# A change to a kernel

A Trainium2 kernel in raw Bass. Each change is traced through the code before it is run; then its result is given, and at the end why.

## The inputs

From the reference program:

~~~python
kernel_name = 'mk_early_fusion_embed_d1_tok_img256_r4_73974f'
~~~

The reference program's inputs, by name, type and shape:

~~~text
x: float32 [64, 64, 64, 3]
x_txt: int32 [64, 77]
L0_tok_fc0_w: float32 [3, 32]
L0_tok_fc0_b: float32 [32]
L0_tok_ln0_g: float32 [32]
L0_tok_ln0_b: float32 [32]
L0_tok_w1r: float32 [4, 32, 32, 12, 12]
L0_tok_w1i: float32 [4, 32, 32, 12, 12]
L0_tok_w2r: float32 [4, 32, 32, 12, 12]
L0_tok_w2i: float32 [4, 32, 32, 12, 12]
L0_tok_conv_w: float32 [4, 32, 32]
L0_tok_conv_b: float32 [4, 32]
L0_tok_ln_g: float32 [4, 32]
L0_tok_ln_b: float32 [4, 32]
L0_tok_fc1_w: float32 [32, 128]
L0_tok_fc1_b: float32 [128]
L0_tok_fc2_w: float32 [128, 64]
L0_tok_fc2_b: float32 [64]
L0_tok_fc3_w: float32 [64, 1]
L0_tok_fc3_b: float32 [1]
L0_txt_token_emb: float32 [8000, 64]
L0_txt_instr_emb: float32 [1024, 64]
L0_txt_arg_emb: float32 [1024, 64]
L0_txt_gamma: float32 [64]
L0_txt_beta: float32 [64]
L0_attn_W_qkv: float32 [192, 64]
L0_attn_W_proj: float32 [64, 64]
L0_attn_b_proj: float32 [64]
L0_attn_temperature: float32 [1]
L0_ffn_route_id: int32 [64]
L0_ffn_Wi: float32 [128, 64]
L0_ffn_bi: float32 [128]
L0_ffn_Wr: float32 [2, 16, 128, 128]
L0_ffn_br: float32 [2, 16, 128]
L0_ffn_Ws: float32 [2, 1, 128, 128]
L0_ffn_bs: float32 [2, 1, 128]
L0_ffn_Wo: float32 [64, 128]
L0_ffn_bo: float32 [64]
~~~

## The kernel

This version passes the check below. Parts that the changes do not touch are left out, as marked.

~~~python
import numpy as np
import concourse.bass as bass
from concourse import mybir
from contextlib import ExitStack, nullcontext
F32 = mybir.dt.float32
I32 = mybir.dt.int32
ALU = mybir.AluOpType
ACT = mybir.ActivationFunctionType
AX = mybir.AxisListType
IMGS, Y, X, C = 64, 64, 64, 32
PAIRS = IMGS // 2
KX, KYH = 12, 12
KY = 2 * KYH
MODES = KYH * KX
LAYERS = 4
CH = C // 2
STEM = 0
COUPLES = PAIRS // 2
TRIG = 2 * KX
EPS = 1e-5
# ... lines 21 to 27 stand in the diff
def at_least(eng, sem, value):
    if isinstance(value, int) and value <= 0:
        return
    eng.wait_ge(sem, value)
def waits_apart(eng, passed):
    eng.sem_inc(passed, 1)
def couple(step, i, per, pairs=2):
    for p in range(pairs):
        for j in range(per):
            step(i, p, j)
def each_step(eng, step, drain, per):
    couple(step, 0, per)
    couple(step, 1, per)
    with eng.Fori(2, COUPLES - 1) as i:
        couple(step, i, per)
    couple(step, COUPLES - 1, per)
    couple(step, COUPLES, per, drain)
def behind(i, p, j, lag, per):
    n, j = divmod(per * p + j - lag, per)
    i, p = i + n // 2, n % 2
    if isinstance(i, int) and not 0 <= i < COUPLES:
        return None
    return i, p, j
def token_network(nc, t, tokens):
    with ExitStack() as ctx:
# ... lines 53 to 57 left out
        g_dram = nc.dram_tensor("g_scratch", [KY, 2, IMGS, 2, 6 * CH * 2], F32).ap()
        wsb = sb("wsb", [128, MODES, 2, C])
# ... lines 60 to 73 left out
        sums, root, inv, step = ([sb(f"{n}{h}", [128, 2, 16]) for h in range(2)] for n in ("sums", "root", "inv", "step"))
# ... lines 75 to 85 left out
        a1 = sb("a1", [128, 4, 512])
        a2 = [sb(f"a2{k}", [128, 2, 512]) for k in range(2)]
        a2h = [a2, [sb(f"a2h{k}", [128, 2, 512]) for k in range(2)]]
        hst = [wsb[:, 16 * p:16 * p + 16].rearrange("p m s c -> p (m s c)") for p in range(2)]
        ident = sb("ident", [128, 128])
        d1 = sb("d1", [128, 2, 2 * KX, 2])
        cy = sb("cy", [128, KY])
        gbx = sb("gbx", [128, LAYERS, 2, C])
# ... lines 94 to 97 left out
        cw = sb("cw", [128, LAYERS, 2 * C])
        cwm = sb("cwm", [128, LAYERS, 2])
        cwl = sb("cwl", [128, 2 * C])
        cb = sb("cb", [64, LAYERS, C])
        cbm = sb("cbm", [64, LAYERS])
# ... lines 103 to 118 left out
        fc3b = sb("fc3b", [128, 1])
        state = sb("state", [128, TXT], I32)
        idx = sb("idx", [128, 3, TH], I32)
        emb = sb("emb", [128, TH, 64])
        txt_gb = sb("txt_gb", [128, 2, 64])
        tstat = sb("tstat", [128, TH])
        tmhalf = sb("tmhalf", [128, TH])
        PAD = 64
# ... lines 127 to 137 stand in the diff
        def main_ps(s, h, u):
            return ps[:, u if is_last(s) else 2 * h + u, :]
        def quad_ps(h):
            return ps[:, h, 0:128]
        t_mid, t_last = ps[:, 4, :], ps[:, 2, :]
        z_mid, z_last = [ps[:, 5 + c, :] for c in range(2)], [ps[:, 6 + c, 0:128] for c in range(2)]
        x_ps = ps[:, 6, 0:2 * MODES]
        a_ps = ps[:, 7, 0:8 * TRIG * 2]
# ... lines 146 to 152 left out
        passed = sem("passed")
# ... lines 154 to 191 left out
        mix_ready = sem("mix_ready")
# ... lines 193 to 205 left out
        idx_ready = sem("idx_ready")
        gathered = sem("gathered")
        tnorm = sem("tnorm")
        trstd_ready = sem("trstd_ready")
        txt_out = sem("txt_out")
        block = ctx.enter_context(nc.Block())
        loads = [(wgram, t["fc0g"]), (pick, t["pick"]), (f0x, t["fc0x"]), (cb, t["conv_b"]), (cw, t["conv_w"]), (gbx, t["gbx"]), (lnp, t["lnp"]), (stem_gb, t["stem_gb"]),
                 (ident, t["ident"]), (d1, t["d1"]), (cy, t["cy"])]
# ... lines 214 to 220 stand in the diff
            return s * PAIRS + g
        def where(i, p, h, lag):
            c = behind(i, p, h, lag, 2)
            return c and (2 * c[0] + c[1], c[2])
        def stored(eng, s, e):
            at_least(eng, g_out[e % ROWBUFS], 32 * (KY // 2 // ROWBUFS * (s - 1) + e // ROWBUFS))
        def by_group(bank):
            return bank.rearrange("i (a s g c) -> i g s a c", s=2, g=2, c=CH)
        def load_rows(eng, b, g, c):
            src = g_dram[:, c, bass.ds(2 * g, 2)].rearrange("k m b n -> k (m b n)")
            eng.dma_start(gin[64 * c:64 * c + KY].rearrange("k m s a c -> k (m s a c)"), src).then_inc(gt_in[b], 16)
            for n in range(2):
                eng.dma_start(gin[64 * c + 32:64 * c + 32 + KY, :, n].rearrange("k m a c -> k m (a c)"),
                              src.rearrange("k (m s n) -> k m s n", m=4, s=2)[:, :, 1 - n]).then_inc(gt_in[b], 16)
        def store_rows(eng, s, e, j):
            for b in range(2):
                eng.wait_ge(gs_ready[b], KY // 2 * (s - 1) + e + 1)
            waits_apart(eng, passed)
# ... lines 239 to 241 left out
        def all_stored(eng, s):
            for n in range(ROWBUFS):
                eng.wait_ge(g_out[n], 32 * (KY // 2 // ROWBUFS) * s)
            waits_apart(eng, passed)
# ... lines 246 to 252 left out
        def _(sp):
            for dst, src in loads:
                sp.dma_start(dst[:], src[:]).then_inc(const_in, 16)
# ... lines 256 to 267 left out
            for dst, src in late_loads:
                sp.dma_start(dst[:], src[:]).then_inc(late_in, 16)
            for dst, name in ((state[:], "state"), (pos, "pos"), (txt_gb[:], "txt_gb")):
                sp.dma_start(dst, t[name]).then_inc(txt_in, 16)
            sp.wait_ge(zeroed, 1)
            def load_w(s, i):
                if not (isinstance(i, int) and i == 0 and isinstance(s, int) and s == 0):
                    sp.wait_ge(w_cent, s * COUPLES + i)
                    waits_apart(sp, passed)
# ... lines 277 to 280 left out
            def store_h(s, g, h):
                sp.wait_ge(hc_ready, 4 * rank(s, g) + 2 * h + 2)
                waits_apart(sp, passed)
# ... lines 284 to 287 left out
            def stem_step(i, p, h):
                g = 2 * i + p
                if behind(i, p, h, 0, 2):
                    if p == 0 and h == 0:
                        load_w(0, i)
                    if h == 1 and (nxt := behind(i, p, 0, -4, 2)):
                        sp.wait_ge(main_ready, 2 * rank(0, g) + 2)
                        waits_apart(sp, passed)
                        load_x(nxt[0], nxt[1])
                if h == 0 and not (isinstance(i, int) and g == 0) and behind(i, p, h, 0, 2) and (nxt := behind(i, p, h, -2, 2)):
                    sp.wait_ge(norm_ready, 4 * g)
                    waits_apart(sp, passed)
# ... lines 300 to 306 left out
            def between(s, final):
                for h in range(2):
                    sp.wait_ge(h_out[h], 16 * PAIRS * s)
                waits_apart(sp, passed)
# ... lines 311 to 318 left out
                waits_apart(sp, passed)
                load_both(1 if final else 0, 1)
            def layer_pass(s):
                between(s, False)
                def step(i, p, h):
                    g = 2 * i + p
                    if p == 0 and h == 0 and behind(i, p, h, 0, 2):
                        load_w(s, i)
                    if nxt := where(i, p, h, -2):
                        sp.wait_ge(main_ready, 2 * rank(s, g) + h + 1)
                        waits_apart(sp, passed)
                        load_h(0, *nxt)
                    if h == 1 and behind(i, p, h, 0, 2) and (nxt := where(i, p, 0, -4)):
                        sp.wait_ge(gt_ready, rank(s, g) + 1 - PAIRS + 1)
                        waits_apart(sp, passed)
                        load_both(0, nxt[0])
                    if h == 0:
                        for lag in (3, 2):
                            if c := where(i, p, h, lag):
                                store_h(s, *c)
                each_step(sp, step, 2, 2)
            def last_pass(s):
                between(s, True)
                def step(i, p, h):
                    g = 2 * i + p
                    if behind(i, p, h, 0, 2) and (nxt := where(i, p, h, -4)):
                        if h == 0:
                            sp.wait_ge(gt_ready, rank(s, g) + 1 - PAIRS + 1)
                            waits_apart(sp, passed)
                            load_both(p, nxt[0])
                        sp.wait_ge(main_ready, 2 * rank(s, g) + h + 1)
                        waits_apart(sp, passed)
                        load_h(p, *nxt)
                    if h == 0 and (c := behind(i, p, 1, 4, 2)):
                        n = 2 * c[0] + c[1]
                        sp.wait_ge(hst_ready, 2 * n + 2)
                        waits_apart(sp, passed)
                        for m in range(2):
                            for k in range(2):
                                for u in range(2):
                                    row = 32 * (2 * k + u)
                                    sp.dma_start(
                                        tokens[bass.ds(2 * n + m, 1)].rearrange("a y x -> (a y) x")[0:Y]
                                        .rearrange("(e k u v) x -> k u v e x", k=2, u=2, v=2)[k, u],
                                        hst[c[1]][row:row + 2].rearrange("v (e m x) -> v m e x", m=2, x=64)[:, m]
                                        ).then_inc(tok_out[c[1]], 16)
                    if isinstance(i, int) and i == COUPLES - 1 and p == 0 and h == 0:
                        sp.wait_ge(tnorm, TNORM)
                        sp.dma_start(tokens[:, Y:Y + TH, :], emb[0:64]).then_inc(txt_out, 16)
                        sp.dma_start(tokens[:, Y + TH:TOK, :], emb[64:128, 0:TXT - TH]).then_inc(txt_out, 16)
                each_step(sp, step, 2, 2)
# ... lines 370 to 373 left out
            for p in range(2):
                sp.wait_ge(tok_out[p], 128 * COUPLES)
        @block.tensor
        def _(pe):
# ... lines 378 to 406 left out
            def conv(s, b, g, h):
                if is_last(s):
                    pe.wait_ge(h_in[b][h], 16 * ((LAYERS - 1) * PAIRS * (1 - b) + (g - b) // 2 + 1) if isinstance(g, int)
# ... lines 410 to 414 left out
                waits_apart(pe, passed)
# ... lines 416 to 424 left out
            def modes(z, b, k, col):
                for c in range(2):
                    for u in range(2):
                        rows = slice(64 * c, 64 * c + 64)
# ... lines 429 to 432 left out
            def i1(s, g, first, end):
                if first == 0:
                    pe.wait_ge(gt_ready, rank(s, g) - PAIRS + 1)
                    pe.wait_ge(x_ready, PAIRS * s if isinstance(g, int) and g < 3 else rank(s, g) - 2)
                    waits_apart(pe, passed)
# ... lines 438 to 441 left out
            def i1_last(b, g, h, e):
                if h == 0 and e == 0:
                    pe.wait_ge(gt_ready, rank(LAYERS, g) - PAIRS + 1)
                if isinstance(g, int):
                    at_least(pe, zl_ready, 8 * g + 4 * h + 2 * e)
                waits_apart(pe, passed)
# ... lines 448 to 536 left out
            def stem():
                def step(i, p, h):
                    if behind(i, p, h, 0, 2):
                        widen_stem(p, i, h)
                    if p == 1 and h == 1 and behind(i, p, h, 0, 2):
                        at_least(pe, x_ready, 2 * i - 1)
                        waits_apart(pe, passed)
                        keep_awake(xs_ps[:, 0, :], 112, 3)
                    if c := where(i, p, h, 3):
                        channels_out(*c)
                    if h == 1 and (c := behind(i, p, h, 2, 2)):
                        f1_x(c[1], 2 * c[0] + c[1])
                    if c := behind(i, p, h, 2, 2):
                        turn_x(c[1], 2 * c[0] + c[1], h)
                    if h == 0 and (c := where(i, p, h, 3)):
                        f2_x(c[0])
                    if h == 1 and (c := where(i, p, h, 4)):
                        modes_out(c[0])
# ... lines 555 to 614 left out
            def mix(s):
                before = KY // 2 * (s - 1)
                pe.wait_ge(x_ready, PAIRS * s)
                pe.wait_ge(w_cent, COUPLES * s)
                pe.wait_ge(hc_ready, 4 * PAIRS * s)
                waits_apart(pe, passed)
                for e in range(KY // 2):
                    if e >= 4:
                        for b in range(2):
                            pe.wait_ge(gs_ready[b], before + e - 3)
                        waits_apart(pe, passed)
# ... lines 626 to 633 left out
                    last.then_inc(mix_ready, 1)
                pe.wait_ge(gs_ready[0], before + KY // 2 - 3)
                waits_apart(pe, passed)
                keep_awake(ps[:, 0, :], 512, 6)
                for b in range(2):
                    pe.wait_ge(gs_ready[b], KY // 2 * s)
                waits_apart(pe, passed)
            def fc1_rows(g, h, k):
                n = 4 * g + 2 * h + k
                pe.wait_ge(hc_ready, 4 * PAIRS * LAYERS + n + 1)
                at_least(pe, a2_ready, n)
                pe.wait_ge(zl_ready, batches_before(g, h, k))
                for y in range(4):
                    rows = slice(32 * y, 32 * y + 32)
# ... lines 648 to 673 left out
            def last_pass(s):
                def step(i, p, h):
                    g = 2 * i + p
                    heads, c, nxt = where(i, p, h, 2), where(i, p, h, 1), where(i, p, h, -2)
                    for k in range(2):
                        if heads:
                            fc1_rows(*heads, k)
                        if k == 0 and behind(i, p, h, 0, 2):
                            widen(s, p, g, h)
                            conv(s, p, g, h)
                        if k == 1 and (d := where(i, p, h, 3)):
                            fc3_rows(*d)
                        if heads:
                            fc2_rows(*heads, k)
                        if nxt:
                            i1_last(1 - p, *nxt, k)
                        if c:
                            turn_last(*c, k)
                each_step(pe, step, 2, 2)
# ... lines 693 to 706 left out
        def _(act):
            act.wait_ge(const_in, NCONST)
            act.wait_ge(consts_ready, CONSTS)
            def square(s, g, h, u):
# ... lines 711 to 713 left out
                if is_last(s):
                    dst = sql[u][:, :, 0:C, :].rearrange("p v c r -> p v (c r)")
                else:
                    dst = sq[u][:, 0:C, :].rearrange("p (v c) n -> p v (c n)", v=2)
# ... lines 718 to 727 left out
            def hc_copy(s, g, h, k):
# ... lines 729 to 731 left out
                dst = ho[h][:, 4 * k:4 * k + 4].rearrange("p a n -> p (a n)")
# ... lines 733 to 735 left out
                else:
                    nc.scalar.copy(dst, t_mid).then_inc(hc_ready, 1)
# ... lines 738 to 740 left out
            def affine(g, h, k):
                act.wait_ge(t_ready, 4 * rank(LAYERS, g) + 2 * h + k + 1)
# ... lines 743 to 752 left out
            def x_copy(s, g):
                act.wait_ge(x_psr, rank(s, g) + 1)
                dst = xsb[:, :, bass.ds(2 * g, 2)]
                if s is STEM:
                    nc.scalar.activation(dst, xs_ps.rearrange("p m k -> p k m"), ACT.Copy, scale=stem_gb[:, 2:3]).then_inc(x_ready, 1)
                else:
                    nc.scalar.copy(dst, x_ps.rearrange("p (m k) -> p k m", m=2)).then_inc(x_ready, 1)
            def coefficients(s, g, n):
                if n == 0:
                    act.wait_ge(gt_in[0], 96 * (rank(s, g) - PAIRS + 1))
                dst, src = gt[0][:, :, :, n, :], gin[:, :, n].rearrange("k m a c -> k c m a")
                if n == 0:
                    nc.scalar.copy(dst, src)
                else:
                    nc.scalar.activation(dst, src, ACT.Copy, scale=side[:]).then_inc(gt_ready, 1)
# ... lines 768 to 781 left out
                def step(i, p, h):
                    g, out = 2 * i + p, where(i, p, h, 3)
                    if out:
                        hc_copy(STEM, *out, 0)
                    if behind(i, p, h, 0, 2):
                        stem_root(g, h)
                    if out:
                        hc_copy(STEM, *out, 1)
                    if h == 1 and (c := where(i, p, h, 2)):
                        ax_copy(c[0])
                    if c := where(i, p, h, 2):
                        hx_copy(*c)
                    if h == 0 and (c := where(i, p, h, 3)):
                        xk_copy(c[0])
                    if h == 1 and (c := where(i, p, h, 4)):
                        x_copy(STEM, c[0])
# ... lines 798 to 840 left out
            def mix(s):
                for e in range(KY // 2):
                    stored(act, s, e)
                    act.wait_ge(mix_ready, KY // 2 * (s - 1) + e + 1)
# ... lines 845 to 858 left out
            def gelu2(g, h, k):
                act.wait_ge(f2_psr, 4 * g + 2 * h + k + 1)
                at_least(act, f3_psr, 2 * g + h - 1)
                nc.scalar.activation(a2h[h][k][:], f2_ps, ACT.Gelu, bias=fc2b[:]).then_inc(a2_ready, 1)
            def last_pass(s):
                def step(i, p, h):
                    heads, c = where(i, p, h, 2), where(i, p, h, 1)
                    for k in range(2):
                        if heads:
                            gelu1(*heads, k)
                        if k == 0 and behind(i, p, h, 0, 2):
                            square(s, 2 * i + p, h, 0)
                            square(s, 2 * i + p, h, 1)
                        if heads:
                            gelu2(*heads, k)
                        if c:
                            affine(*c, k)
                each_step(act, step, 2, 2)
# ... lines 877 to 886 left out
            conv_weights(LAYERS)
            mix(LAYERS)
            for h in range(2):
                act.wait_ge(h_out[h], 16 * PAIRS * LAYERS)
            last_pass(LAYERS)
        @block.vector
        def _(dve):
            def text_rows():
                n = 0
                def link(*ins):
                    nonlocal n
                    for x in ins:
                        x.then_inc(scan, 1)
                    n += len(ins)
                    dve.wait_ge(scan, n)
                v = nc.vector
                link(*[v.memset(tile, 0.0) for tile in (*add, *top)], v.memset(idx[:], 0), v.memset(tmhalf[:], -0.5))
                dve.wait_ge(txt_in, 48)
                link(v.tensor_scalar(add[0][:, PAD + 1:], state[:, 0:TXT - 1], 5.0, None, ALU.is_equal))
                link(v.tensor_tensor(top[0][:, PAD:], add[0][:, PAD:], pos, ALU.mult))
                b = 0
                for d in (1, 2, 4, 8, 16, 32, 64):
                    link(v.tensor_tensor(add[1 - b][:, PAD:], add[b][:, PAD:], add[b][:, PAD - d:PAD - d + TXT], ALU.add),
                         v.tensor_tensor(top[1 - b][:, PAD:], top[b][:, PAD:], top[b][:, PAD - d:PAD - d + TXT], ALU.max))
                    b = 1 - b
                link(v.tensor_tensor(args, pos, top[b][:, PAD:], ALU.subtract))
                for half in range(2):
                    k, r, w = TH * half, slice(64 * half, 64 * half + 64), TH if half == 0 else TXT - TH
                    for m, src in enumerate((state[r, k:k + w], add[b][r, PAD + k:PAD + k + w], args[r, k:k + w])):
                        v.tensor_copy(idx[r, m, 0:w], src).then_inc(idx_ready, 1)
            def chained(n):
                def link(*ins):
                    nonlocal n
                    for x in ins:
                        x.then_inc(tnorm, 1)
# ... lines 922 to 951 stand in the diff
            small = [(cb[:], cbm[:], [64, LAYERS, C]),
                     (cw[:, 0:LAYERS - 1].rearrange("p l (c v) -> p l v c", v=2), cwm[:, 0:LAYERS - 1], [128, LAYERS - 1, 2, C]),
                     (cw[:, LAYERS - 1].rearrange("p (v c) -> p v c", v=2), cwm[:, LAYERS - 1], [128, 2, C]),
                     (wgram[:], wgm[:], [128, 1 + XCH, C]),
                     (f0x[:].rearrange("p w (a c b) -> p (w a) b c", a=2, b=2), f0xm[:], [128, 4, 2, C])]
            for n, (tile, mean, shape) in enumerate(small):
                nc.vector.tensor_reduce(mean, tile, axis=AX.X, op=ALU.add).then_inc(small_step, 1)
                dve.wait_ge(small_step, 2 * n + 1)
                nc.vector.tensor_scalar(mean, mean, 1.0 / C, None, ALU.mult).then_inc(small_step, 1)
                dve.wait_ge(small_step, 2 * n + 2)
                nc.vector.tensor_tensor(tile, tile, mean.unsqueeze(len(shape) - 1).to_broadcast(shape), ALU.subtract
# ... lines 963 to 965 left out
            nc.vector.tensor_tensor(gprod[:], wgram[:, 1:1 + XCH], wgram[:, 0:1].to_broadcast([128, XCH, C]), ALU.mult
                                    ).then_inc(small_step, 1)
            dve.wait_ge(small_step, steps + 1)
            nc.vector.tensor_reduce(gram[:], gprod[:], axis=AX.X, op=ALU.add).then_inc(small_step, 1)
            dve.wait_ge(small_step, steps + 2)
            nc.vector.tensor_tensor(gram[:], gram[:], pick[:, 32:32 + XCH], ALU.add).then_inc(small_step, 1)
            dve.wait_ge(small_step, steps + 3)
            wide = [128, 2, XCH, 16]
            nc.vector.tensor_tensor(quad[:], gram[:].unsqueeze(1).unsqueeze(3).to_broadcast(wide),
                                    pick[:, 0:32].rearrange("p (u n) -> p u n", u=2).unsqueeze(2).to_broadcast(wide), ALU.mult
# ... lines 976 to 979 left out
            for u in range(2):
                nc.vector.memset(sq[u][:, C:C + 1, :], C * EPS).then_inc(consts_ready, 1)
                nc.vector.memset(sql[u][:, :, C:C + 1, :], C * EPS).then_inc(consts_ready, 1)
            nc.vector.tensor_scalar(stem_gb[:, 3:4], stem_gb[:, 3:4], float(Y * X), None, ALU.mult).then_inc(consts_ready, 1)
            for gain in (gbx[:, :, 0, :], lnp[:, 0:1], stem_gb[:, 0:1], stem_gb[:, 2:3]):
                nc.vector.tensor_scalar(gain, gain, float(np.sqrt(C)), None, ALU.mult).then_inc(consts_ready, 1)
            nc.vector.memset(ps[:, 4:8, :], 0.0).then_inc(consts_ready, 1)
            dve.wait_ge(consts_ready, CONSTS - 1)
            nc.vector.tensor_scalar(cb[:], cb[:], float(Y * X), None, ALU.mult).then_inc(consts_ready, 1)
            dve.wait_ge(consts_ready, CONSTS)
            def reduce(s, g, h, u):
# ... lines 991 to 993 left out
                if is_last(s):
                    dst, src = var[u][:].rearrange("p (v r) -> p v r", v=2), sql[u][:].rearrange("p v c r -> p v r c")
                else:
                    dst, src = var[u][:], sq[u][:].rearrange("p c n -> p n c")
                nc.vector.tensor_reduce(dst, src, axis=AX.X, op=ALU.add).then_inc(var_ready, 1)
            def normalise(s, g, h, u):
# ... lines 1000 to 1009 left out
                nc.vector.tensor_tensor(by_px(zt[h][:, u]), by_px(main_ps(s, h, u)), scale, ALU.mult).then_inc(norm_ready, 1)
            def by_input(tile, h):
                return tile.rearrange("p u k v r -> p u (k v) r")[:, :, :, 8 * h:8 * h + 8]
            def quad_form(i, p, h):
                g = 2 * i + p
                q = 2 * g + h
                if h == 0:
                    dve.wait_ge(xp_in[p], 16 * (i + 1))
                dve.wait_ge(main_ready, q + 1)
                nc.vector.tensor_tensor(prod[h][:].rearrange("p u k (v r) -> p u (k v) r", v=2),
                                        quad_ps(h).rearrange("p (u k r) -> p u k r", u=2, r=8), by_input(xp[p], h), ALU.mult
                                        ).then_inc(prod_ready, 1)
                dve.wait_ge(prod_ready, q + 1)
                at_least(dve, root_ready, q - 1)
                nc.vector.tensor_reduce(sums[h][:], prod[h][:].rearrange("p u k n -> p u n k"), axis=AX.X, op=ALU.add
                                        ).then_inc(var_ready, 1)
                dve.wait_ge(var_ready, 2 * q + 1)
                nc.vector.tensor_scalar(sums[h][:], sums[h][:], C * EPS, None, ALU.max).then_inc(var_ready, 1)
            def stem_scale(g, h):
# ... lines 1029 to 1033 left out
                v.tensor_tensor(step[h][:], inv[h][:], inv[h][:], ALU.mult).then_inc(newton, 1)
                dve.wait_ge(newton, 4 * q + 2)
                v.scalar_tensor_tensor(step[h][:], step[h][:], -0.5, sums[h][:], ALU.mult, ALU.mult).then_inc(newton, 1)
                dve.wait_ge(newton, 4 * q + 3)
                v.scalar_tensor_tensor(inv[h][:], step[h][:], 1.5, inv[h][:], ALU.add, ALU.mult).then_inc(newton, 1)
            def stem_normalise(i, p, h):
# ... lines 1040 to 1044 left out
                for u in range(2):
                    part = (slice(None), u, slice(None), slice(None), slice(8 * h, 8 * h + 8))
                    nc.vector.tensor_tensor(hx[p][part], xp[p][part],
                                            inv[h][:, u].rearrange("p (v r) -> p v r", v=2).unsqueeze(1)
                                            .to_broadcast([128, XCH, 2, 8]), ALU.mult).then_inc(norm_ready, 1)
            def channels(s, which):
                return gbx[:, bass.ds(s, 1), which, :].rearrange("p a c -> p (a c)")
            def gain(s, g, h, u):
                z = zt[h][:, u].rearrange("p (c n) -> p c n", c=C)
                dve.wait_ge(norm_ready, 4 * rank(s, g) + 2 * h + u + 1)
                nc.vector.tensor_tensor(z, z, channels(s, 0).unsqueeze(2).to_broadcast([128, C, 16]), ALU.mult
                                        ).then_inc(gain_ready, 1)
            def bias(s, g, h, u):
                z = zt[h][:, u].rearrange("p (c n) -> p c n", c=C)
                dve.wait_ge(gain_ready, 4 * rank(s, g) + 2 * h + u + 1)
                nc.vector.tensor_tensor(z, z, channels(s, 1).unsqueeze(2).to_broadcast([128, C, 16]), ALU.add
# ... lines 1061 to 1071 left out
            def coefficients(b, g):
                dve.wait_ge(gt_in[b], 48 * (g - b) + 96 + 96 * (LAYERS - 1) * PAIRS * (1 - b))
                for n in range(2):
                    dst, src = gt[b][:, :, :, n, :], gin[:, :, n].rearrange("k m a c -> k c m a")
                    if n == 0:
                        nc.vector.tensor_copy(dst, src)
                    else:
                        nc.vector.tensor_scalar(dst, src, side[:], None, ALU.mult).then_inc(gt_ready, 1)
            def w_sum(s, i):
                dve.wait_ge(w_in, 16 * (COUPLES * s + i + 1))
                if not (isinstance(i, int) and i == 0 and s is STEM):
                    dve.wait_ge(w_cent, COUPLES * s + i)
                nc.vector.tensor_reduce(wmean[:], wsb[:, bass.ds(i * WCH, WCH)],
                                        axis=AX.X, op=ALU.add).then_inc(w_mean, 1)
            def stem():
# ... lines 1087 to 1098 stand in the diff
                    couple(step, i, 2)
                text_rows()
                with dve.Fori(2, COUPLES) as i:
                    couple(step, i, 2)
                couple(step, COUPLES, 2, 3)
            def layer(s):
                def even(i, p):
                    here, old = where(i, p, 0, 0), where(i, p, 0, 1)
# ... lines 1107 to 1138 left out
                each_step(dve, lambda i, p, h: odd(i, p) if h else even(i, p), 2, 2)
            def last_pass(s):
                def step(i, p, h):
                    c, nxt = where(i, p, h, 1), where(i, p, h, -2)
                    if c:
                        normalise(s, *c, 0)
                        normalise(s, *c, 1)
                    if behind(i, p, h, 0, 2):
                        reduce(s, 2 * i + p, h, 0)
                    if nxt:
                        z_copy_last(1 - p, *nxt, 0)
                    if behind(i, p, h, 0, 2):
                        reduce(s, 2 * i + p, h, 1)
                    if h == 1 and (soon := where(i, p, 0, -4)):
                        coefficients(p, soon[0])
                    if d := where(i, p, h, 3):
# ... lines 1155 to 1165 stand in the diff
                    at_least(dve, tok_out[b], 64 * (g - b))
                nc.vector.tensor_scalar(hst[b][:, 512 * h:512 * h + 512], f3_ps, fc3b[:], None, ALU.add).then_inc(hst_ready, 1)
            def mix(s):
                for e in range(KY // 2):
                    stored(dve, s, e)
                    dve.wait_ge(mix_ready, KY // 2 * (s - 1) + e + 1)
                    copy = nc.vector.tensor_copy(gs[e % ROWBUFS][:, :, 0], by_group(ps[:, 2 * (e % 4), 0:KX * C]))
                    if e == 0:
                        copy.then_inc(gs_part, 1)
                        dve.wait_ge(gs_part, s)
                        dc = gs[0][0:IMGS, :, 0, 0, 0, :]
                        copy = nc.vector.tensor_tensor(dc, dc, cb[:, bass.ds(s - 1, 1), :]
                                                       .rearrange("p a (g c) -> p (a g) c", g=2), ALU.add)
                    copy.then_inc(gs_ready[0], 1)
            stem()
            dve.wait_ge(x_ready, PAIRS)
            nc.vector.tensor_scalar(xsb[:, 0, :], xsb[:, 0, :], stem_gb[:, 3:4], None, ALU.add).then_inc(dc_ready, 1)
# ... lines 1183 to 1194 stand in the diff
                    z_copy_last(0, 0, h, e)
            coefficients(1, 1)
            last_pass(LAYERS)
        @block.gpsimd
        def _(pool):
            nc.gpsimd.memset(gin[:], 0.0).then_inc(zeroed, 1)
            pool.wait_ge(const_in, NCONST)
            pool.wait_ge(consts_ready, CONSTS)
            def rstds(s, g, h, u):
                pool.wait_ge(var_ready, 4 * rank(s, g) + 2 * h + u + 1)
                nc.gpsimd.tensor_tensor(rstd[u][:], var[u][:], mhalf[:], ALU.pow).then_inc(rstd_ready, 1)
            def w_centre(s, i):
                k = COUPLES * s + i
                chunk = wsb[:, bass.ds(i * WCH, WCH)]
                if s is STEM and isinstance(i, int) and i == 0:
                    pool.wait_ge(late_in, NLATE)
                pool.wait_ge(w_mean, k + 1)
                waits_apart(pool, passed)
                nc.gpsimd.tensor_scalar(wmean[:], wmean[:], 1.0 / C, None, ALU.mult).then_inc(w_sub, 1)
                pool.wait_ge(w_sub, 2 * k + 1)
                nc.gpsimd.tensor_tensor(chunk, chunk, wmean[:].unsqueeze(3).to_broadcast([128, WCH, 2, C]),
                                        ALU.subtract).then_inc(w_sub, 1)
                pool.wait_ge(w_sub, 2 * k + 2)
# ... lines 1218 to 1252 stand in the diff
HEADS, HD = 8, 8
HID, EXPERTS = 128, 16
QPAD = 160
assert 3 * BLK == TOK and KEY0[2] + KEYS == TOK
def attention_and_experts(nc, t, tokens, out):
    with ExitStack() as ctx:
        def sb(name, shape, dt=F32):
# ... lines 1260 to 1367 left out
        def at(i, p, b, lag):
# ... lines 1369 to 1372 left out
        def _(sp):
            for dst, name in loads:
                sp.dma_start(dst[:], t[name]).then_inc(t_const, 16)
# ... lines 1376 to 1382 left out
            for dst, name in expert_loads:
                sp.dma_start(dst[:], t[name]).then_inc(t_experts, 16)
            sp.wait_ge(t_setup, 4)
            def step(i, p, b):
                if b == 0 and at(i, p, 0, 0):
                    if not (isinstance(i, int) and i == 0):
                        sp.wait_ge(h1_ready, num(i, p) - 1)
                        waits_apart(sp, t_passed)
                    load(xr[p], i, p, xr_in[p])
                if b == 0 and at(i, p, 0, 0) and (c := at(i, p, 0, -6)):
                    sp.wait_ge(xn_ready, num(i, p) + 1)
                    waits_apart(sp, t_passed)
                    load(xs[p], c[0], c[1], xs_in[p])
                if b == 0 and (c := at(i, p, 0, 9)):
                    sp.wait_ge(fin_ready, num(c[0], c[1]) + 1)
                    waits_apart(sp, t_passed)
                    for m in range(2):
                        sp.dma_start(out[bass.ds(2 * num(c[0], c[1]) + m, 1)].rearrange("a (b r) d -> (a r) b d", b=3),
                                     fin[c[1]][64 * m:64 * m + BLK]).then_inc(fin_out[c[1]], 16)
            each_step(sp, step, 3, 3)
            for p in range(2):
                sp.wait_ge(fin_out[p], 32 * COUPLES)
        @block.tensor
        def _(pe):
# ... lines 1407 to 1409 left out
            def front1(i, p):
# ... lines 1411 to 1413 left out
                waits_apart(pe, t_passed)
# ... lines 1415 to 1431 left out
            def scores(i, p, b):
# ... lines 1433 to 1437 left out
                waits_apart(pe, t_passed)
                for h in range(2):
                    for m in range(2):
                        rows = slice(64 * h, 64 * h + 64)
# ... lines 1442 to 1466 left out
            def back_o(i, p):
                g = num(i, p)
                pe.wait_ge(osb_ready, g + 1)
                pe.wait_ge(q_ready, min(g + 3, PAIRS) if isinstance(g, int) else g + 3)
                waits_apart(pe, t_passed)
# ... lines 1472 to 1479 left out
            def back_y(i, p):
# ... lines 1481 to 1483 left out
                waits_apart(pe, t_passed)
# ... lines 1485 to 1593 left out
            def step(i, p, b):
                here, prev, old = at(i, p, 0, 0), at(i, p, 0, 3), at(i, p, 0, 6)
                nxt = here and at(i, p, 0, -3)
                if c := at(i, p, b, 1):
                    pT_copy(*c)
                if b == 0 and nxt:
                    xT_copy(*nxt[0:2])
                if b == 0 and old:
                    yT_copy(*old[0:2])
                if b == 1 and prev:
                    oT_copy(*prev[0:2])
                if b == 1 and old:
                    relu_layer(old[0], old[1], 0)
                if here:
                    exp(i, p, b)
                if b == 0 and nxt:
                    qk_copy(*nxt[0:2])
                if b == 0 and old:
                    relu_in(*old[0:2])
                if b == 1 and nxt:
                    v_copy(*nxt[0:2])
                if b == 1 and old:
                    relu_layer(old[0], old[1], 1)
            each_step(act, step, 2, 3)
        @block.vector
        def _(dve):
# ... lines 1620 to 1631 left out
            nc.vector.tensor_scalar(hmask[:], hmask[:], temp[:], None, ALU.mult).then_inc(t_setup, 1)
            def norm(x, n, sq, st, mu, va, chain, base, va_ready, g, free):
                wide = [128, 3, 64]
                nc.vector.tensor_reduce(st[:], x[:], axis=AX.X, op=ALU.add).then_inc(chain, 1)
                dve.wait_ge(chain, base + 4 * g + 1)
                nc.vector.tensor_scalar(mu[:], st[:], 1.0 / 64, None, ALU.mult).then_inc(chain, 1)
                dve.wait_ge(chain, base + 4 * g + 2)
                free()
                nc.vector.tensor_tensor(n[:], x[:], mu[:].unsqueeze(2).to_broadcast(wide), ALU.subtract).then_inc(chain, 1)
                dve.wait_ge(chain, base + 4 * g + 3)
                nc.vector.tensor_tensor(sq[:], n[:], n[:], ALU.mult).then_inc(chain, 1)
                dve.wait_ge(chain, base + 4 * g + 4)
                nc.vector.tensor_reduce(va[:], sq[:], axis=AX.X, op=ALU.add).then_inc(va_ready, 1)
            def norm_end(n, rs, rs_ready, n_ready, g):
                dve.wait_ge(rs_ready, 2 * g + 2)
                nc.vector.tensor_tensor(n[:], n[:], rs[:].unsqueeze(2).to_broadcast([128, 3, 64]), ALU.mult).then_inc(n_ready, 1)
# ... lines 1648 to 1654 left out
            def with_mask(i, p, b):
# ... lines 1656 to 1659 left out
                nc.vector.tensor_tensor(tile[:].rearrange("p (a h) k -> p a h k", a=2),
                                        s_ps.rearrange("p a (h k) -> p a h k", h=4),
                                        mask[:, b, :].unsqueeze(1).unsqueeze(1).to_broadcast([128, 2, 4, KEYS]),
                                        ALU.add).then_inc(sm_ready, 1)
            def row_max(i, p, b):
# ... lines 1665 to 1668 left out
                nc.vector.tensor_reduce(mx[n][:], sm[n][:], axis=AX.X, op=ALU.max).then_inc(mx_ready, 1)
            def o_norm(i, p):
# ... lines 1671 to 1676 left out
                nc.vector.tensor_tensor(osb[:].rearrange("p b (h d) -> p (b h) d", h=HEADS),
                                        sums[:, :, 0:HD], rden[:].unsqueeze(2).to_broadcast([128, 3 * HEADS, HD]),
                                        ALU.mult).then_inc(osb_ready, 1)
# ... lines 1680 to 1697 left out
            def final(i, p):
# ... lines 1699 to 1711 left out
            def step(i, p, b):
                here, prev, old = at(i, p, 0, 0), at(i, p, 0, 3), at(i, p, 0, 6)
                nxt, nxt2 = here and at(i, p, 0, -3), here and at(i, p, 0, -6)
                if here:
                    with_mask(i, p, b)
                if b == 0 and old:
                    norm_end(yn, rs2, rs2_ready, yn_ready, num(old[0], old[1]))
                if b == 0 and nxt:
                    norm1_end(*nxt[0:2])
                if here:
                    row_max(i, p, b)
                if b == 0 and (c := at(i, p, 0, 9)):
                    final(*c[0:2])
                if b == 0 and prev:
                    o_norm(*prev[0:2])
                if b == 1 and prev:
                    weights(*prev[0:2])
                if b == 2 and prev:
                    residual(*prev[0:2])
                if b == 2 and nxt2:
                    norm1(*nxt2[0:2])
            each_step(dve, step, 3, 3)
        @block.gpsimd
        def _(pool):
            pool.wait_ge(t_setup, 6)
            def power(va, rs, va_ready, rs_ready, i, p):
                g = num(i, p)
                pool.wait_ge(va_ready, g + 1)
                waits_apart(pool, t_passed)
                nc.gpsimd.tensor_scalar(va[:], va[:], 1.0 / 64, EPS, ALU.mult, ALU.add).then_inc(rs_ready, 1)
                pool.wait_ge(rs_ready, 2 * g + 1)
                nc.gpsimd.tensor_tensor(rs[:], va[:], mh[:], ALU.pow).then_inc(rs_ready, 1)
            def keys(i, p, m):
# ... lines 1745 to 1748 left out
                wide = [128, HEADS // 2, TOK]
# ... lines 1750 to 1767 left out
            def step(i, p, b):
                here, prev = at(i, p, 0, 0), at(i, p, 0, 3)
                nxt, nxt2 = here and at(i, p, 0, -3), here and at(i, p, 0, -6)
                if here:
                    shift(i, p, b)
                if b < 2 and nxt:
                    keys(nxt[0], nxt[1], b)
                if b == 2 and prev:
                    power(va2, rs2, va2_ready, rs2_ready, *prev[0:2])
                if b == 2 and nxt2:
                    power(va1, rs1, va1_ready, rs1_ready, *nxt2[0:2])
                if b == 2 and prev:
                    with_bias(*prev[0:2])
            each_step(pool, step, 2, 3)
def layouts(inp):
# ... lines 1783 to 1806 left out
    out["conv_w"] = np.concatenate([cw[:, 0:LAYERS - 1], cw[:, LAYERS - 1:].transpose(0, 1, 3, 2).reshape(128, 1, C, 2)],
                                   axis=1).reshape(128, LAYERS, 2 * C)
# ... lines 1809 to 1841 left out
    out["txt_gb"] = np.tile(np.stack([f("L0_txt_gamma"), f("L0_txt_beta")])[None], (128, 1, 1))
    for k in ("token_emb", "instr_emb", "arg_emb"):
        out[k] = f("L0_txt_" + k)
    rows = lambda a: np.concatenate([a, np.zeros((128 - len(a),) + a.shape[1:])])
# ... lines 1846 to 1901 left out
~~~

## The check

Each version is built for the chip and then run in the instruction-level simulator with its race detector on. The run must end, and the outputs must be finite and agree with the reference within bounds. A version can fail by a data race, a semaphore race, a deadlock, NaN or inf, wrong values, a read of memory that it has not written, or a refusal by the build. The simulator fills memory that was never written with NaN and refuses most reads of bytes that still belong to an earlier tile.

## Change 1, to the kernel above

~~~diff
--- before.py
+++ after.py
@@ -21,7 +21,8 @@
 TXT = 77
 TOK = Y + TXT
 TH = (TXT + 1) // 2
-GATHERS = 8
+GATHERS = 3
+TEXT = 3 * ((TXT + 1) // 2) // (4 * GATHERS) + 2
 XCH = 4
 WCH = MODES // COUPLES
 ROWBUFS = 6
@@ -127,11 +128,7 @@
         add = [a1[:, b, 0:PAD + TXT] for b in range(2)]
         top = [a2[0][:, b, 0:PAD + TXT] for b in range(2)]
         pos, args = a1[:, 0, 256:256 + TXT], a2[0][:, 0, 256:256 + TXT]
-        more = a2h[1][0][:].rearrange("p u n -> p (u n)")[:, 0:64 * (TH - 25)].rearrange("p (a n) -> p a n", n=64)
-        by_row = lambda flat: flat.rearrange("p (a n) -> p a n", n=64)
-        a2_rows = [by_row(tile[:].rearrange("p u n -> p (u n)")) for tile in a2]
-        rows1 = [(slice(0, C), by_row(a1[:].rearrange("p y n -> p (y n)"))), (slice(C, TH), a2_rows[0][:, 0:TH - C])]
-        rows2 = [(slice(0, 9), a2_rows[0][:, 7:16]), (slice(9, 25), a2_rows[1]), (slice(25, TH), more)]
+        rows = [emb] + [wsb[:, 32 + 39 * n:32 + 39 * n + TH].rearrange("p m s c -> p m (s c)") for n in range(2)]
         ps = ctx.enter_context(nc.psum_tensor("ps", [128, 8, 512], F32))
         def is_last(s):
             return isinstance(s, int) and s == LAYERS
@@ -214,7 +211,7 @@
         late_loads = [(dyi, t["dyi"]), (ex, t["ex"]), (sgn, t["sgn"]), (side, t["side"]), (fc1, t["fc1_w"]), (fc1b, t["fc1_b"]),
                       (fc2, t["fc2_w"]), (fc2b, t["fc2_b"]), (fc3, t["fc3_w"]), (fc3b, t["fc3_b"])]
         CONSTS = 20
-        TNORM = 16
+        TNORM = 11
         NCONST = 16 * len(loads)
         NLATE = 16 * len(late_loads)
         def rank(s, g):
@@ -922,30 +919,36 @@
                     n += len(ins)
                     dve.wait_ge(tnorm, n)
                 return link
-            def text_sum():
-                v, wide, link = nc.vector, [128, TH, 64], chained(0)
-                dve.wait_ge(gathered, 16 * 3 * TH)
-                for rows in (rows1, rows2):
-                    link(*[v.tensor_tensor(emb[:, piece], emb[:, piece], tile, ALU.add) for piece, tile in rows])
-                link(v.tensor_reduce(tstat[:], emb[:], axis=AX.X, op=ALU.add))
-                link(v.tensor_scalar(tstat[:], tstat[:], 1.0 / 64, None, ALU.mult))
-                link(v.tensor_tensor(emb[:], emb[:], tstat[:].unsqueeze(2).to_broadcast(wide), ALU.subtract))
-            def text_squares():
-                v, link = nc.vector, chained(TNORM - 8)
-                link(*[v.tensor_tensor(tile, emb[:, piece], emb[:, piece], ALU.mult) for piece, tile in rows1])
-                link(*[v.tensor_reduce(tstat[:, piece], tile, axis=AX.X, op=ALU.add) for piece, tile in rows1])
-                link(v.tensor_scalar(tstat[:], tstat[:], 1.0 / 64, EPS, ALU.mult, ALU.add))
-            def text_end(n):
+            def text_part(n):
                 v, wide = nc.vector, [128, TH, 64]
+                per_row = lambda: tstat[:].unsqueeze(2).to_broadcast(wide)
                 if n == 0:
+                    dve.wait_ge(gathered, 16 * 3 * TH)
+                elif n == 9:
                     dve.wait_ge(trstd_ready, 1)
-                    v.tensor_tensor(emb[:], emb[:], tstat[:].unsqueeze(2).to_broadcast(wide), ALU.mult).then_inc(tnorm, 1)
-                if n == 1:
-                    dve.wait_ge(tnorm, TNORM - 2)
-                    v.tensor_tensor(emb[:], emb[:], txt_gb[:, 0:1, :].to_broadcast(wide), ALU.mult).then_inc(tnorm, 1)
+                else:
+                    dve.wait_ge(tnorm, n if n < 9 else n - 1)
+                if n in (0, 1):
+                    last = v.tensor_tensor(emb[:], emb[:], rows[1 + n], ALU.add)
                 if n == 2:
-                    dve.wait_ge(tnorm, TNORM - 1)
-                    v.tensor_tensor(emb[:], emb[:], txt_gb[:, 1:2, :].to_broadcast(wide), ALU.add).then_inc(tnorm, 1)
+                    last = v.tensor_reduce(tstat[:], emb[:], axis=AX.X, op=ALU.add)
+                if n == 3:
+                    last = v.tensor_scalar(tstat[:], tstat[:], 1.0 / 64, None, ALU.mult)
+                if n == 4:
+                    last = v.tensor_tensor(emb[:], emb[:], per_row(), ALU.subtract)
+                if n == 5:
+                    last = v.tensor_tensor(rows[1], emb[:], emb[:], ALU.mult)
+                if n == 6:
+                    last = v.tensor_reduce(tstat[:], rows[1], axis=AX.X, op=ALU.add)
+                if n == 7:
+                    last = v.tensor_scalar(tstat[:], tstat[:], 1.0 / 64, EPS, ALU.mult, ALU.add)
+                if n == 9:
+                    last = v.tensor_tensor(emb[:], emb[:], per_row(), ALU.mult)
+                if n == 10:
+                    last = v.tensor_tensor(emb[:], emb[:], txt_gb[:, 0:1, :].to_broadcast(wide), ALU.mult)
+                if n == 11:
+                    last = v.tensor_tensor(emb[:], emb[:], txt_gb[:, 1:2, :].to_broadcast(wide), ALU.add)
+                last.then_inc(tnorm, 1)
             for p in range(2):
                 nc.vector.memset(xin[p][:], 1.0).then_inc(xin_ones, 1)
             dve.wait_ge(const_in, NCONST)
@@ -1087,12 +1090,12 @@
                 def step(i, p, h):
                     old = behind(i, p, h, 1, 2)
                     here = behind(i, p, h, 0, 2)
+                    if here:
+                        quad_form(i, p, h)
                     if old:
                         o = 2 * old[0] + old[1]
                         stem_scale(o, old[2])
                         stem_normalise(*old)
-                    if here:
-                        quad_form(i, p, h)
                     if p == 0 and h == 1 and here:
                         w_sum(STEM, i)
                 for i in range(2):
@@ -1155,11 +1158,19 @@
                         out_copy(*d, 1 - p if h else p)
                     if nxt:
                         z_copy_last(1 - p, *nxt, 1)
-                    if isinstance(i, int) and i == 1 and p == 0:
-                        text_end(h)
-                    if isinstance(i, int) and i == 1 and p == 1 and h == 0:
-                        text_end(2)
-                each_step(dve, step, 2, 2)
+                    if isinstance(i, int) and TEXT - 2 < i < TEXT + 1:
+                        n = 4 * (i - TEXT + 1) + 2 * p + h
+                        for part in ((0,), (1,), (2, 3), (4,), (5,), (6, 7), (), (9,))[n] if n < 8 else ():
+                            text_part(part)
+                    if isinstance(i, int) and i == TEXT + 1 and p == 0:
+                        text_part(10 + h)
+                for i in range(2):
+                    couple(step, i, 2)
+                with dve.Fori(2, TEXT - 1) as i:
+                    couple(step, i, 2)
+                for i in range(TEXT - 1, COUPLES):
+                    couple(step, i, 2)
+                couple(step, COUPLES, 2, 2)
             def out_copy(g, h, b):
                 dve.wait_ge(f3_psr, 2 * g + h + 1)
                 if h == 0:
@@ -1183,12 +1194,10 @@
             dve.sem_inc(gain_ready, 4 * PAIRS)
             dve.wait_ge(late_in, NLATE)
             mix(1)
-            text_sum()
             with dve.Fori(1, LAYERS) as s:
                 z_copy(s, 0)
                 layer(s)
                 mix(s + 1)
-            text_squares()
             coefficients(0, 0)
             for h in range(2):
                 for e in range(2):
@@ -1218,35 +1227,43 @@
                 waits_apart(pool, passed)
                 nc.gpsimd.tensor_tensor(chunk[:, :, 0, :], chunk[:, :, 0, :], sgn[:].unsqueeze(2).to_broadcast([128, WCH, C]),
                                         ALU.mult).then_inc(w_cent, 1)
-            def run_pass(s, final=False):
+            def run_pass(s):
                 def step(i, p, h):
                     if behind(i, p, h, 0, 2):
                         for u in range(2):
                             rstds(s, 2 * i + p, h, u)
-                        if p == 0 and h == 1 and not final:
+                        if p == 0 and h == 1:
                             w_centre(s, i)
                 each_step(pool, step, 0, 2)
+            def last_pass(s):
+                def step(i, p, h):
+                    if isinstance(i, int):
+                        gather(GATHERS * (4 * i + 2 * p + h))
+                    for u in range(2):
+                        rstds(s, 2 * i + p, h, u)
+                    if isinstance(i, int) and i == TEXT and p == 1 and h == 0:
+                        pool.wait_ge(tnorm, TNORM - 3)
+                        nc.gpsimd.tensor_tensor(tstat[:], tstat[:], tmhalf[:], ALU.pow).then_inc(trstd_ready, 1)
+                for i in range(TEXT + 1):
+                    couple(step, i, 2)
+                with pool.Fori(TEXT + 1, COUPLES) as i:
+                    couple(step, i, 2)
             def stem():
                 for i in range(COUPLES):
                     w_centre(STEM, i)
-                    if i == 1:
-                        pool.wait_ge(idx_ready, 6)
-                    if i > 0:
-                        gather(GATHERS * (i - 1), min(GATHERS, 3 * TH - GATHERS * (i - 1)))
-            def gather(first, count):
-                for k, c in [divmod(n, TH) for n in range(first, first + count)]:
-                    dst = emb[:, c, :] if k == 0 else [tile[:, c - at.start, :] for at, tile in (rows1, rows2)[k - 1]
-                                                       if at.start <= c < at.stop][0]
+            def gather(first):
+                for k, c in [divmod(n, TH) for n in range(first, min(first + GATHERS, 3 * TH))]:
                     nc.gpsimd.indirect_dma_start(
-                        out=dst, out_offset=None, in_=t[("token_emb", "instr_emb", "arg_emb")[k]],
+                        out=rows[k][:, c, :], out_offset=None, in_=t[("token_emb", "instr_emb", "arg_emb")[k]],
                         in_offset=bass.IndirectOffsetOnAxis(ap=idx[:, k, c:c + 1], axis=0)).then_inc(gathered, 16)
             stem()
             pool.sem_inc(rstd_ready, 4 * PAIRS)
             with pool.Fori(1, LAYERS) as s:
                 run_pass(s)
-            pool.wait_ge(tnorm, TNORM - 3)
-            nc.gpsimd.tensor_tensor(tstat[:], tstat[:], tmhalf[:], ALU.pow).then_inc(trstd_ready, 1)
-            run_pass(LAYERS, final=True)
+            pool.wait_ge(idx_ready, 6)
+            pool.wait_ge(mix_ready, KY // 2 * LAYERS)
+            waits_apart(pool, passed)
+            last_pass(LAYERS)
 BLK = TOK // 3
 KEYS = 119
 KEY0 = [0, 11, 22]
~~~

### Trace

1. Hunks in order.
- Constants: `GATHERS` 8 to 3; `TEXT` added. TXT = 77, TH = 39, so TEXT = 117 // 12 + 2 = 11.
- Buffers: `rows1`, `rows2`, `more` in `a1`, `a2`, `a2h` give way to `rows` = `emb` plus two slices of `wsb`.
- `TNORM` 16 to 11.
- DVE: `text_sum`, `text_squares`, `text_end` become `text_part(n)`, touching `emb`, `tstat`, `rows`, `tnorm`, `gathered`, `trstd_ready`.
- DVE stem: `quad_form` moves ahead of `stem_scale` and `stem_normalise`.
- DVE `last_pass`: new loop split, and the text parts at i = 10, 11, 12.
- DVE main: the calls of `text_sum()` and `text_squares()` go.
- Pool: gathers move from `stem` to a new `last_pass`, with waits on `idx_ready` and `mix_ready`; the `pow` moves to i = 11.

2. Shapes of `rows`. `wsb` is [128, 144, 2, 32]. The slices are modes 32..70 and 71..109, each rearranged to [128, 39, 64]. `hst` takes modes 0..31, so `out_copy` and the token stores share no byte with them. The two slices are disjoint and end at 110 of 144. `emb` is [128, 39, 64]; `rows[k][:, c, :]` is [128, 64] for all three. Other functions assign `rows` locally (`rows = slice(...)`), which shadows only inside them. No space is added.

3. Do the gathers overwrite weights that are still needed? The writers of `wsb` are SP `load_w` and Pool `w_centre`; the readers are DVE `w_sum`, Pool and PE `mix`. Weights are loaded for s = 0..3 and consumed by mix(1..4). PE increments `mix_ready` on the last matmul of each e: 12 per mix, 48 in all. Pool runs `pool.wait_ge(mix_ready, KY // 2 * LAYERS)` = 48 before the first gather. The Trainium skill states that matmuls complete in program order, so every weight read is over. PE waited on `w_cent` before mixing, so the Pool writes are over too; `w_sum` waited on `w_in`, covering the loads. The final pass of Pool has no `w_centre`. Closed.

4. Can that Pool wait hang? mix(4) needs `w_cent` 64, `x_ready`, `hc_ready` and `gs_ready`; the Pool part of this (run_pass 1..3 and the stem) is issued before the wait. The printed `mix` bodies on DVE and ACT wait on stores and `mix_ready`, not on Pool. `idx_ready` 6 comes from six copies in `text_rows` during the stem. Closed.

5. Gather count. First index = 3 * (4i + 2p + h). Step 0 gives 0..2; step 20 (i = 5) gives 60..62; step 38 (i = 9, p = 1, h = 0) gives 114..116. Later steps up to 47 give an empty range through `min(first + GATHERS, 3 * TH)`. That is 117 gathers, 16 each, or 1872 = `16 * 3 * TH`. The wait is for the full total, so overlapping DMAs on one semaphore are harmless. idx column 38 of the upper half keeps its memset 0, a valid row. Closed.

6. `tnorm` values. Parts run at i = 10: n = 0..3 give (0), (1), (2, 3), (4); at i = 11: (5), (6, 7), (), (9); at i = 12, p = 0: 10 and 11. Part k for k = 1..7 waits for k, which the k preceding increments meet. Part 7 makes 8. Pool waits `TNORM - 3` = 8. Part 9 waits `trstd_ready` 1 and makes 9; part 10 waits 10 - 1 = 9; part 11 waits 10 and makes 11 = TNORM, for which SP waits. Part 8 is absent, and `n if n < 9 else n - 1` accounts for it. Only DVE increments `tnorm`. Closed.

7. Cycle between Pool and DVE? Part 0 at DVE (10,0,0) needs the gathers of Pool step 38. Before that step Pool needs `var_ready` only through pair 19, h = 0, whose reduces DVE has already issued. Pool's `pow` sits after `rstds` at (11,1,0), which needs the reduces of DVE (11,1,0); the eight parts end at DVE (11,0,1). DVE waits for `trstd_ready` at (11,1,1), after those reduces. SP waits for 11 only at i = 15, and DVE gives it at (12,0,1). No cycle.

8. Arithmetic and hazards of the parts. Sum of three rows, mean, subtract, square into `rows[1]`, reduce, 1/64 plus EPS, `pow` with `tmhalf` = -0.5, then gain and bias. `rows[1]` was last read in part 0. Every link is waited on before the next part, and each `tstat` rewrite follows its reader. `tmhalf` reaches Pool through the `scan` chain and `idx_ready`. Shapes are [128, 39, 64] throughout; `tensor_tensor` with `pow` on Pool is the form `rstds` uses. Closed.

9. Waits lost with the removed blocks. Formerly the gathers into `a1` and `a2` followed `idx_ready`. Now the last reads of `add[b]` and `args` are the idx copies, and ACT later writes those tiles in `gelu1`. Is that ordered? The DVE copies are in the stem; fc1 waits on `zl_ready`, raised by much later DVE work, and ACT's MLP stage follows fc1. The Trainium skill gives VectorE as strict FIFO, so reads of an earlier DVE instruction precede later completions. The tiles are also no longer DMA targets, so nothing is left in flight. Closed.

10. Stem reorder, hazards, with q = 2g + h. At step q DVE now does quad_form(q), then scale and normalise of q - 1. `sums[h]` is last read by stem_scale(q - 2), done in step q - 1, and by ACT's root, covered by `at_least(dve, root_ready, q - 1)`. DVE waits on `newton` after reading `sums`. `prod[h]` of q - 2 was reduced, with a wait on `var_ready`. `root[h]` is rewritten by ACT only after `var_ready` 2q + 2, past stem_scale(q - 2). Closed.

11. Stem reorder, deadlock. quad_form(g,0) needs `xp` of g, which SP loads at (g - 1,0) after `norm_ready` 4(g - 1); that needs normalise(g - 2,1), run in DVE step (g - 1,0). First trips: g = 0 skips the wait in `if h == 0 and not (isinstance(i, int) and g == 0)`, and at g = 1 SP waits for 4, given by normalise(0,1) in DVE step (1,0) before quad_form(2,0). `main_ready` q + 1 needs PE step q's `widen_stem`, first in its step; PE step q - 1 needs turn_x(q - 3), with its normalise in DVE step q - 2. The PE wait `x_ready` 2i - 1 needs ACT step 4i + 1, two steps back. The drain step 16 has no `here` and finishes the last normalise. The extra waits of `widen_stem` and `stem_normalise` are left out. The printed dependences form no cycle.

12. DVE `last_pass` loop: range(2), Fori(2, 10), 10..15, then couple 16 with two pairs equals the old drain of 2. Integer pairs 20..29 reach functions which already got integers at both ends; `at_least` waits normally for them. `out_copy` b follows lag 3 as before. Pool covers 0..11 and then 12..15 with the same `rstds`. Closed.

13. Weighing: no fault was found. The riskiest new access is the gather into `wsb` modes 32..109, closed by `pool.wait_ge(mix_ready, KY // 2 * LAYERS)`. The residual doubt is in left-out waits of the stem after the reorder. The forecast is a pass.

Verdict before the run: it passes the check (chance of passing: 84 in 100).

### Result

The version passed the check. It also gave the right result on a Trainium2 chip.

## Why change 1 passed

A near version deadlocked:

~~~text
DeadlockException: Deadlock detected!
simulate(): machine quiescent with 14 timeline(s) still parked — deadlock:
  Core 0: DVE waits for PL, PL waits for DVE.
  The program has branches, so an instruction said to be still to come may never run.
  Core 0: DVE is stuck at I-9056 (EventSemaphore, just before kernel.py:1013): rstd_ready (Sem121) is 600 and must be >= 601. PL I-10417 (TensorTensor, kernel.py:1214) would add 1, but comes 4 instructions after I-10402, where PL is stuck; 7 more instructions would add to it.
[cut]
~~~

From that version to this one:

~~~diff
--- before.py
+++ after.py
@@ -1242,9 +1242,10 @@
                     for u in range(2):
                         rstds(s, 2 * i + p, h, u)
-                for i in range(TEXT):
+                    if isinstance(i, int) and i == TEXT and p == 1 and h == 0:
+                        pool.wait_ge(tnorm, TNORM - 3)
+                        nc.gpsimd.tensor_tensor(tstat[:], tstat[:], tmhalf[:], ALU.pow).then_inc(trstd_ready, 1)
+                for i in range(TEXT + 1):
                     couple(step, i, 2)
-                pool.wait_ge(tnorm, TNORM - 3)
-                nc.gpsimd.tensor_tensor(tstat[:], tstat[:], tmhalf[:], ALU.pow).then_inc(trstd_ready, 1)
-                with pool.Fori(TEXT, COUPLES) as i:
+                with pool.Fori(TEXT + 1, COUPLES) as i:
                     couple(step, i, 2)
             def stem():
~~~

The easiest place to break was Pool's `pool.wait_ge(tnorm, TNORM - 3)`, that is 8. In the near version it stood after couples 0..10, before any `rstds` of i = 11.

DVE brings `tnorm` to 8 with part 7, in its step (11,0,1). That step begins with `normalise(s, *c, 0)` for pair 22, h = 0. By the count, `rstd_ready` must then be 128 + 3·128 + 88 + 1 = 601. The message shows 600 with 601 wanted, and a Pool `TensorTensor` that would add 1 standing four instructions after the one where Pool is stuck. The message gives Pool's parked instruction only as I-10402, but the printed order shows that it is the `tnorm` wait: at 600 Pool has finished couples 0..10, that wait is next on its queue, and `tnorm` stands at 6 after parts 0..5. Each queue issues in order, so neither moved.

Here `if isinstance(i, int) and i == TEXT and p == 1 and h == 0:` follows that step's `rstds`. Pool has then covered pair 22 whole and pair 23, h = 0. DVE can pass (11,0,1), raise `tnorm` to 8 and later find `trstd_ready` at (11,1,1), whose own `normalise` needs only pair 23, h = 0.

The rule comes from the code and the message: a wait must not precede, on its own queue, an increment that its producer needs first.

The trace in hindsight. Step 7 decided it and placed `pow` correctly, but only by `var_ready` and `reduce`. It left out the direction that deadlocked the near version: DVE's `normalise` waiting on `rstd_ready` before parts 6 and 7.

Step 7 is false in "only through pair 19, h = 0": the gather precedes `rstds` in its step, so Pool needs `var_ready` only through pair 18, h = 1. The conclusion is unharmed.

Step 9 is false in two places. The tile of `args`, `a2[0]`, is written by the printed `gelu2` at h = 0, since `a2h[0]` is `a2`; and `a1` is still a DMA target, of SP's load of `pos`. Its conclusion is unharmed: PE issues fc2, for which `gelu2` waits, after fc1, and `dve.wait_ge(txt_in, 48)` covers that load.

Step 9 rested on the left-out `gelu1`, step 10 on the left-out `stem_root`, and step 11 openly on left-out waits. The passing run settles the deadlock doubt of step 11 for the simulator, and the chip run also gave the right result.

To carry over. When a one-off wait is put into a software-pipelined pass, list every increment the waiting engine still owes at that point, and check that the producer's earlier instructions, lagged ones included, need none of them.
